# Two conditioned layers: multi-head softmax attention, then linear attention

A Trainium2 kernel in raw Bass, and a series of changes to it. Each change is traced through the code, then its result is given.

The kernel runs a masked 16-head softmax attention layer and an 8-head linear attention layer over two batches of 1024 tokens, each layer closed by a normalisation modulated by the conditioning and an output projection. The main loop has `STEPS` = 128 steps: the tensor engine makes scores in `sT`, the scalar engine exponentiates them into `prob`, and the tensor engine accumulates values in `acc`. The loop's other matmuls are keys: the row maxima come from `stream`, the rest (transposes, projections) have a slot in `at`, two slots to a step, and all share the three banks `B8[5:8]`. `place` gives each key a ready count raised by the tensor engine and a done count raised by the scalar or vector engine that empties its bank. Every engine walks its own list built from the same placement, and explicit semaphores are all that orders one engine against another.

## The inputs

The reference program's inputs, by name, type and shape:

~~~text
x: float32 [2, 1024, 256]
cond_2048: float32 [2, 512]
mask_BxS_ff1: float32 [2, 1024]
mask_BxSx1_fk1: float32 [2, 1024, 1]
L0_cond_norm_w: float32 [256]
L0_cond_norm_b: float32 [256]
L0_cond_q_w: float32 [256, 256]
L0_cond_q_b: float32 [256]
L0_cond_k_w: float32 [256, 256]
L0_cond_k_b: float32 [256]
L0_cond_v_w: float32 [256, 256]
L0_cond_v_b: float32 [256]
L0_cond_emb_w: float32 [512, 512]
L0_cond_emb_b: float32 [512]
L0_cond_sb_norm_w: float32 [256]
L0_cond_sb_norm_b: float32 [256]
L0_cond_out_w: float32 [256, 256]
L0_cond_out_b: float32 [256]
L1_cond_ln_w: float32 [256]
L1_cond_ln_b: float32 [256]
L1_cond_Wq: float32 [256, 256]
L1_cond_bq: float32 [256]
L1_cond_Wk: float32 [256, 256]
L1_cond_bk: float32 [256]
L1_cond_Wv: float32 [256, 256]
L1_cond_bv: float32 [256]
L1_cond_W_emb: float32 [512, 512]
L1_cond_b_emb: float32 [512]
L1_cond_ln2_w: float32 [256]
L1_cond_ln2_b: float32 [256]
L1_cond_W_out: float32 [256, 256]
L1_cond_b_out: float32 [256]
~~~

## The kernel

This version passes the check below. Parts that the changes do not touch are left out, as marked.

~~~python
from contextlib import ExitStack
from dataclasses import dataclass
import numpy as np
import concourse.bass as bass
from concourse import mybir
@dataclass(frozen=True)
class Unit:
    bank: object
    ready: object
    ready_at: int
    done: object
    done_at: int
    former: object
def two_layer_conditioned_attention(
    nc: bass.Bass,
    x, cond, mask0, mask1,
    norm_w, norm_b, q_w, q_b, k_w, k_b, v_w, v_b, emb_w, emb_b, sb_norm_w, sb_norm_b, out_w, out_b,
    ln_w, ln_b, Wq, bq, Wk, bk, Wv, bv, W_emb, b_emb, ln2_w, ln2_b, W_out, b_out,
    out,
):
    F32, F32R = mybir.dt.float32, mybir.dt.float32r
    ALU, ACT, AX = mybir.AluOpType, mybir.ActivationFunctionType, mybir.AxisListType
    B, T, D = x.shape
    P = 128
    NT = T // P
    KC = D // P
    HALF = 512
    NH = T // HALF
    H0, H1 = 16, 8
    DH0, DH1 = D // H0, D // H1
    GH = 4
    GC = GH * DH0
    HG = H0 // GH
    G = B * HG
    E = cond.shape[1]
    EC = E // P
    EPS = 1e-5
    BIG = 1e6
    PARTS = 2
    PIECES = 3
    TILE = P // 2
    ROW_MASK = PIECES * DH0
    ROW_MAX = ROW_MASK + PARTS
    ROWS = ROW_MAX + PARTS
    SLOTS = 3
    VW = DH0 + 1
    SUBS = G * NH
    STEPS = SUBS * NT
    QT = HALF // P
    MAXES = GH * QT * NH
    AHEAD = MAXES + 8
# ... lines 52 to 54 left out
    COL = dict(zip(names, np.concatenate([[0], np.cumsum(sizes)[:-1]]).astype(int).tolist()))
    LAYERS = 4 * B * NH
    NV, NV0 = sum(sizes), COL["sb_w"]
    ctx = ExitStack()
    with ctx:
        def sb(name, shape, dt=F32):
            return ctx.enter_context(nc.sbuf_tensor(name, shape, dt))
        def sem(name):
            return ctx.enter_context(nc.semaphore(name))
# ... lines 64 to 111 left out
        def by_tile(flat):
            return flat.rearrange("p (t d) -> p t d", d=D)
        def by_channel(flat):
            return flat.rearrange("p (k n) -> p k n", k=KC)
        TD = NT * D
# ... lines 117 to 127 left out
        sT = [ctx.enter_context(nc.psum_tensor(f"sT{i}", [P, 2 * HALF], F32)) for i in range(2)]
        single = [ctx.enter_context(nc.psum_tensor(f"bank{i}", [P, HALF], F32)) for i in range(4, 8)]
        B8 = [sT[i // 2][:, (i % 2) * HALF:(i % 2 + 1) * HALF] for i in range(4)] + [t[:, :] for t in single]
        acc = B8[4]
        x_in = [sem(f"x_in{i}") for i in range(6)]
        vec_in, vec2_in, wqk_in, wv_in, row_in, wo_in, m16_in, embw_in, w1_in = (sem(n) for n in ("vec_in", "vec2_in", "wqk_in", "wv_in", "row_in", "wo_in", "m16_in", "embw_in", "w1_in"))
        mrow_in, mask_out, rows_in, braw_in, cmax_in, stored = (sem(n) for n in ("mrow_in", "mask_out", "rows_in", "braw_in", "cmax_in", "stored"))
        q_in = [sem(f"q_in{i}") for i in range(SLOTS)]
        k_in = [sem(f"k_in{i}") for i in range(HG)]
        parts_out = [sem(f"parts_out{i}") for i in range(2)]
        ident_ready, half_ready, ones_ready, one_ready, zero_ready, bhi_ready, brow_ready, blocks_ready, vone_ready, biased, mrow_ready = (sem(n) for n in ("ident_ready", "half_ready", "ones_ready", "one_ready", "zero_ready", "bhi_ready", "brow_ready", "blocks_ready", "vone_ready", "biased", "mrow_ready"))
        vecT_ready, cols_ready, msplit, mparts_ready, acc_ready = (sem(n) for n in ("vecT_ready", "cols_ready", "msplit", "mparts_ready", "acc_ready"))
        stat_ready, aggr_ready, var_ready, sqrt_ready, pow_ready, shift_ready = (sem(n) for n in ("stat_ready", "aggr_ready", "var_ready", "sqrt_ready", "pow_ready", "shift_ready"))
        pow_first = sem("pow_first")
        kinds = [(kind, b, h) for kind in ("in0", "mid0", "in1", "mid1") for b in range(B) for h in range(NH)]
        z_ready = {key: sem("z_%s_%d_%d" % key) for key in kinds}
        silu_ready = {key: sem("silu_%s_%d_%d" % key) for key in kinds if key[0][:3] == "mid"}
        hi_ready, neg_ready, csplit, crow_ready = (sem(n) for n in ("hi_ready", "neg_ready", "csplit", "crow_ready"))
        sT_ready, exp_done, pv_done, yT_ready, rden_ready = (sem(n) for n in ("sT_ready", "exp_done", "pv_done", "yT_ready", "rden_ready"))
        scond_ready, emb_ready, mod_step, mod_ready = (sem(n) for n in ("scond_ready", "emb_ready", "mod_step", "mod_ready"))
        kmax_ready, kexp_ready, rk_ready, qmax_ready, qsub_ready, qexp_ready, qsum_ready, rq_ready = (sem(n) for n in ("kmax_ready", "kexp_ready", "rk_ready", "qmax_ready", "qsub_ready", "qexp_ready", "qsum_ready", "rq_ready"))
        pro_ready, pro_act, pro_dve = sem("pro_ready"), sem("pro_act"), sem("pro_dve")
        ring_ready, ring_act, ring_dve = sem("ring_ready"), sem("ring_act"), sem("ring_dve")
        end_ready, end_act, end_dve = sem("end_ready"), sem("end_act"), sem("end_dve")
        mask_rows = nc.dram_tensor("mask_rows", [B, PARTS, T], F32, kind="Internal").ap()
        stack_rows = nc.dram_tensor("stack_rows", [G, P, PIECES, T], F32, kind="Internal").ap()
        ON_ACT = {"T", "v", "values", "kT", "qT", "emb"}
        stream = [("max", s, m) for s in range(SUBS) for m in range(MAXES)]
        def maxima(k, p):
            at = AHEAD + 4 * k + 2 * p
            return stream[at:at + 2]
        SMALL = {"T", "kT", "qT", "att", "embT"}
        at = {}
        for s in range(SUBS - 1):
            at["y", s] = 2 * NT * (s + 1) + 2
            at["neg", s + 1] = 2 * NT * (s + 1) - 3
        def put(keys, first):
            held = set(at.values())
            spot = 2 * first
            for key in keys:
                while spot in held or (key[0] not in SMALL and spot % 2 == 0):
                    spot += 1
                at[key] = spot
                spot += 1
            return (spot + 1) // 2
        layer_at = {}
        def layer_norm(kind, b, h, first):
            layer_at[kind, b, h] = first
            return put([("T", kind, b, h, kc) for kc in range(KC)], first + 3)
        def layer_end(kind, b, h, first):
            return put([(kind, b, 2 * h + i) for i in range(2)], first)
        def projections(b, h, first):
            first = put([("keys", b, h, kc) for kc in range(KC)], first)
            first = put([("queries", b, 2 * h + i) for i in range(2)], first)
            return put([("values", b, 2 * h + i) for i in range(2)], first)
        last = put([("T", "in0", 1, h, kc) for h in range(NH) for kc in range(KC)], 1)
        last = put([("emb", 0), ("emb", 1)], last)
        last = put([("qk", 1, 0, n) for n in range(NH)], last)
        last = put([("embT", 0), ("embT", 1)], last)
        last = put([("qk", 1, hg, n) for hg in range(1, HG) for n in range(NH)], last)
        last = put([("v", 1, s) for s in range(4)], last)
        for h in range(NH):
            last = layer_norm("mid0", 0, h, NT * HG * (h + 1) + 2)
            last = layer_end("out0", 0, h, last + 1)
            last = layer_norm("in1", 0, h, last)
            last = projections(0, h, last)
            if h == 0:
                put([("qT", 0, h, kc) for kc in range(KC)], last + 1)
        last = put([("kT", 0, i) for i in range(4)], max(last, at["keys", 0, 1, 1] // 2 + 4))
        last = put([("qT", 0, 1, kc) for kc in range(KC)], last)
        last = put([("att", 0, kc) for kc in range(KC)], last)
        last = put([("y1", 0, s) for s in range(4)], last)
        layer_norm("mid1", 0, 0, last)
        last = layer_norm("mid1", 0, 1, last)
        first = layer_end("out1", 0, 0, last + 1)
        first = layer_norm("mid0", 1, 0, max(first - 3, NT * HG * 3 + 2))
        last = layer_end("out1", 0, 1, last + 3)
        first = layer_end("out0", 1, 0, first + 1)
        first = layer_norm("in1", 1, 0, first)
        projections(1, 0, max(first, last))
        pe_at, act_at, dve_mid, dve_at = ({k: [] for k in range(STEPS + 2)} for _ in range(4))
        begins = {key: i // 2 for key, i in sorted(at.items(), key=lambda item: item[1])}
        for key, k in begins.items():
            assert k < STEPS
            pe_at[k].append(key)
            if key[0] == "qk":
                act_at[k].append(key)
                dve_mid[k + 1].append(key)
            elif key[0] in ON_ACT:
                act_at[k].append(key)
            else:
                dve_at[k].append(key)
            if key[0] == "keys" and key[2] == NH - 1 and key[1] == 0:
                act_at[k + 1].append(("kexp", key[1], key[3]))
            if key[0] == "queries":
                act_at[k + 1].append(("qexp", key[1], key[2]))
            if key[0] == "queries" and key[2] % 2:
                dve_at[k + 2].append(("qsum", key[1], key[2] // 2))
        dve_at[begins["values", 0, 3] + 2].append(("recips", 0))
        for (kind, b, h), k in layer_at.items():
            for i in range(QT):
                (dve_mid if i < 2 else dve_at)[k].append(("stats", kind, b, h, i))
            dve_mid[k + 1].append(("aggr", kind, b, h))
            if kind == "mid0" or (kind == "mid1" and h == 1):
                for hh in ([h] if kind == "mid0" else range(NH)):
                    act_at[begins["T", kind, b, h, 1]].append(("silu", kind, b, hh))
        def dve_step(k):
            if k >= STEPS:
                return dve_mid[k] + dve_at[k]
            return maxima(k, 0) + dve_mid[k] + maxima(k, 1) + dve_at[k]
        LNS = [("in0", b, h) for b in range(B) for h in range(NH)]
        LNS += [key[1:] for k in range(STEPS + 2) for key in dve_step(k) if key[0] == "aggr"]
        on_pool = LNS[NH:]
        LNS += [("mid0", B - 1, 1), ("in1", B - 1, 1), ("mid1", B - 1, 0), ("mid1", B - 1, 1)]
        LN = {key: i for i, key in enumerate(LNS)}
        def layer_before(key):
            same = [other for other in LNS[:LN[key]] if other[2] == key[2]]
            return same[-1] if same else None
        pro_first = [("T", "in0", 0, h, kc) for h in range(NH) for kc in range(KC)]
        pro_first += [("qk", 0, hg, n) for hg in range(3) for n in range(NH)]
        pro_rest = [("qk", 0, 3, n) for n in range(NH)] + [("v", 0, s) for s in range(4)]
        pe_beside, dve_beside = [], []
        for i in range(AHEAD):
            pe_beside.append(stream[i])
            if i % 4 == 3 and i // 4 < len(pro_rest):
                pe_beside.append(pro_rest[i // 4])
            if i == MAXES + 3:
                pe_beside.append(("neg", 0))
            dve_beside.append(stream[i])
            if i % 4 == 1 and 1 <= i // 4 <= NH:
                dve_beside.append(pro_rest[i // 4 - 1])
            if i == MAXES + 3:
                dve_beside.append(("neg", 0))
        b = B - 1
        end_order = [("T", "mid0", b, 1, kc) for kc in range(KC)] + [("out0", b, s) for s in (2, 3)]
        end_order += [("T", "in1", b, 1, kc) for kc in range(KC)] + [("keys", b, 1, kc) for kc in range(KC)]
        end_order += [("queries", b, s) for s in (2, 3)] + [("values", b, s) for s in (2, 3)]
# ... lines 265 to 268 left out
        end_order += [("out1", b, s) for s in range(4)]
        act_end = [("T", "mid0", b, 1, kc) for kc in range(KC)] + [("T", "in1", b, 1, kc) for kc in range(KC)]
        act_end += [("kexp", b, kc) for kc in range(KC)] + [("qexp", b, s) for s in (2, 3)]
        act_end += [("values", b, s) for s in (2, 3)] + [key for key in end_order if key[0] in ("qT", "kT")]
        act_end += [("T", "mid1", b, h, kc) for h in range(NH) for kc in range(KC)]
        def dve_layer(kind, h):
            return [("stats", kind, b, h, i) for i in range(QT)] + [("aggr", kind, b, h), ("z", kind, b, h)]
        dve_end = dve_layer("mid0", 1)
        for s in (2, 3):
            dve_end += [("out0", b, s)] + [("stats", "in1", b, 1, 2 * s - QT + i) for i in range(2)]
        dve_end += [("aggr", "in1", b, 1), ("z", "in1", b, 1)] + [("keys", b, 1, kc) for kc in range(KC)] + [("queries", b, s) for s in (2, 3)]
        dve_end += [("qsum", b, 1), ("recips", b)] + [("att", b, kc) for kc in range(KC)]
        dve_end += [("y1", b, 0), ("y1", b, 1)] + dve_layer("mid1", 0) + [("y1", b, 2), ("y1", b, 3)] + dve_layer("mid1", 1)
        dve_end += [("out1", b, s) for s in range(4)]
        unit = {}
        def place(order, banks, ready, on_act, on_dve, done_act, done_dve, taken=None):
            nth = {key: i + 1 for seq in (on_act, on_dve) for i, key in enumerate(seq)}
            held = [None] * len(banks)
            for i, key in enumerate(order):
                j = i % len(banks)
                if taken is not None:
                    j = min(range(len(banks)), key=lambda x: -len(order) if held[x] is None else taken[held[x]])
                former, held[j] = held[j], key
                unit[key] = Unit(banks[j], ready, i + 1, done_act if key[0] in ON_ACT else done_dve, nth[key], unit.get(former))
        pro_order = pro_first + pro_rest
        in_ring = [key for key in pe_beside if key[0] in ("max", "neg")]
        for k in range(STEPS):
            in_ring += maxima(k, 0) + maxima(k, 1) + pe_at[k]
        in_ring.append(("y", SUBS - 1))
        whole = set(in_ring)
        dve_order = [key for key in dve_beside if key in whole]
        act_order, taken = [], {key: i - len(dve_order) for i, key in enumerate(dve_order)}
        for k in range(STEPS + 2):
            now = [key for key in dve_step(k) if key in whole]
            also = [key for key in act_at[k] if key in whole and key[0] in ON_ACT]
            for j, key in enumerate(now + also):
                taken[key] = 16 * k + j
            dve_order += now
            act_order += also
        dve_order.append(("y", SUBS - 1))
        taken["y", SUBS - 1] = 16 * (STEPS + 2)
        place(pro_order, B8[0:4], pro_ready, [key for key in pro_order if key[0] in ON_ACT], [key for key in pro_order if key[0] == "qk"], pro_act, pro_dve)
        place(in_ring, B8[5:8], ring_ready, act_order, dve_order, ring_act, ring_dve, taken)
        place(end_order, B8[0:8], end_ready, [key for key in act_end if key in end_order], [key for key in dve_end if key in end_order], end_act, end_dve)
        def cell(m):
            return m // 4 % 2, m % 2, m // 8, m // 2 % 2
        def where(k):
            s, c = divmod(k, NT)
            return s, c
        def group(s):
            b, hg = s // (HG * NH), s % HG
            return b, s // HG % NH, hg, b * HG + hg
        block = ctx.enter_context(nc.Block())
        def tiles(ap):
            return ap.rearrange("b (t p) d -> p (b t) d", p=P)
        def loads(eng, name, src, n, dst, base, done):
            at_row = COL[name] - base
            eng.dma_start(dst[at_row:at_row + n, :], src.rearrange("(r p) -> r p", p=P)).then_inc(done, 16)
        @block.sync
        def _(sp):
# ... lines 329 to 344 left out
            for two in range(2):
                rows = slice(two * TILE + ROW_MASK, two * TILE + ROW_MAX)
                sp.dma_start(qs[rows, :, :, :].rearrange("r s c x -> r s (c x)").bitcast(F32), one.to_broadcast([PARTS, SLOTS, T])).then_inc(rows_in, 16)
                rows = slice(two * TILE + ROW_MAX, two * TILE + ROWS)
                sp.dma_start(ks[rows, :, :, :].rearrange("r g c x -> r (g c) x").bitcast(F32), one.to_broadcast([PARTS, HG * 2, T])).then_inc(rows_in, 16)
            sp.wait_ge(mask_out, 16 * B)
            for two in range(2):
                rows = slice(two * TILE + ROW_MASK, two * TILE + ROW_MAX)
                sp.dma_start(ks[rows, :, :, :].rearrange("r g c x -> r (g c) x").bitcast(F32), mask_rows[0].unsqueeze(1).to_broadcast([PARTS, HG * 2, T])).then_inc(rows_in, 16)
            for at_row in (0, 32):
                for i, src in enumerate((v_b, bq, bv)):
# ... lines 356 to 361 left out
            def store_parts(g):
                last = unit["qk", g // HG, g % HG, NH - 1]
                sp.wait_ge(last.done, last.done_at)
                for side, both, single in ((1, 0, 2), (0, 1, 0)):
                    rows = slice(side * GC, (side + 1) * GC)
                    sp.dma_start(stack_rows[g, rows, both:both + 2, :], parts[rows, g % 2, :, :]).then_inc(parts_out[g % 2], 16)
                    sp.dma_start(stack_rows[g, rows, single, :], parts[rows, g % 2, 0, :]).then_inc(parts_out[g % 2], 16)
            def load_keys(g):
                if g >= HG:
                    sp.wait_ge(sT_ready, 2 * NT * (g + 1))
                sp.wait_ge(parts_out[g % 2], 16 * 4 * (g // 2 + 1))
                for two in range(2):
                    src = stack_rows[g, GC + two * GC // 2:GC + (two + 1) * GC // 2, :, :].rearrange("(c p) r n -> (p r) c n", c=2)
                    sp.dma_start(ks[two * TILE:two * TILE + ROW_MASK, g % HG, :, :].bitcast(F32), src).then_inc(k_in[g % HG], 16)
                    if g >= HG:
                        sp.dma_start(ks[two * TILE + ROW_MASK:two * TILE + ROW_MAX, g % HG, :, :].bitcast(F32),
                                     mask_rows[g // HG].unsqueeze(1).to_broadcast([PARTS, 2, T])).then_inc(k_in[g % HG], 16)
            def load_queries(s):
                b, n, hg, g = group(s)
                if s >= SLOTS:
                    sp.wait_ge(sT_ready, 2 * NT * (s - SLOTS + 1))
                for two in range(2):
                    src = stack_rows[g, two * GC // 2:(two + 1) * GC // 2, :, n * HALF:(n + 1) * HALF].rearrange("(c p) r n -> (p r) c n", c=2)
                    sp.dma_start(qs[two * TILE:two * TILE + ROW_MASK, s % SLOTS, :, :].bitcast(F32), src).then_inc(q_in[s % SLOTS], 16)
            def load_max(s):
                sp.wait_ge(crow_ready, s + 1)
                per = PARTS * GH * QT // 2
                for two in range(2):
                    sp.dma_start(qs[two * TILE + ROW_MAX:two * TILE + ROWS, s % SLOTS, :, :].rearrange("r c n -> r (c n)").bitcast(F32),
                                 crows[two * per:(two + 1) * per, s % 2, :]).then_inc(cmax_in, 16)
            def load_mrow(b):
                if b > 0:
                    last = unit["att", b - 1, KC - 1]
                    sp.wait_ge(last.ready, last.ready_at)
                sp.dma_start(mrow, mask1[b].rearrange("t o -> (t o)").partition_broadcast(P)).then_inc(mrow_in, 16)
            def store(b, half):
                last = unit["out1", b, half * 2 + 1]
                sp.wait_ge(last.done, last.done_at)
                at_tile = b * NT + half * NT // 2
                sp.dma_start(tiles(out)[:, at_tile:at_tile + NT // 2, :], xs[:, at_tile:at_tile + NT // 2, :]).then_inc(stored, 16)
# ... lines 402 to 418 left out
            for i, src in enumerate((Wq, Wk, Wv, W_out)):
                sp.dma_start(w1[:, i], src.rearrange("(k p) c -> p k c", p=P)).then_inc(w1_in, 16)
            for k in range(STEPS):
                for g in range(HG, G):
                    if k == begins["qk", 1, g % HG, 1] + 2:
                        store_parts(g)
                s, c = where(k)
                if c == NT - 2 and s + 1 < SUBS:
                    load_max(s + 1)
                if c == 0 and SLOTS <= s + 2 < SUBS:
                    load_queries(s + 2)
                if c == 0 and HG <= s - 1 < G:
                    load_keys(s - 1)
                if k == begins["embT", 1] + 2:
# ... lines 433 to 443 left out
        def _(pool):
            pool.memset(ident[:, :], 0.0).then_inc(ident_ready, 1)
            pool.memset(neghalf[:, :], -0.5)
            pool.memset(ones[:, :].bitcast(F32), 1.0).then_inc(ones_ready, 1)
            pool.memset(prob[0:PARTS, 0, 0:2, :], 1.0).then_inc(one_ready, 1)
            pool.wait_ge(ident_ready, 1)
            pool.wait_ge(one_ready, 1)
            pool.affine_select(out=ident[:, :], in_=ident[:, :], compare_op=ALU.not_equal, fill=1.0, base=0,
                               pattern=[[-1, P]], channel_multiplier=1).then_inc(ident_ready, 1)
            pool.memset(brow[:, :, :].bitcast(F32), 0.0).then_inc(zero_ready, 1)
            pool.memset(vp[:, :, :, :, DH0:VW].rearrange("p b t h o -> p (b t h) o"), 1.0).then_inc(vone_ready, 1)
            pool.memset(blocks[:, :], 0.0).then_inc(blocks_ready, 1)
            for j in range(P // DH1):
                pool.wait_ge(blocks_ready, 1 + j)
                pool.memset(blocks[j * DH1:(j + 1) * DH1, j * DH1:(j + 1) * DH1], 1.0).then_inc(blocks_ready, 1)
            pool.wait_ge(blocks_ready, 1 + P // DH1)
            def source(kind, b, t):
                if kind == "mid0":
                    return y_all[:, b, t, :]
                return q1[:, t, :] if kind == "mid1" else xs[:, b * NT + t, :]
            def power(key):
                L = LN[key]
                pool.wait_ge(var_ready, L + 1)
                pool.tensor_tensor(rstd[:, L, :], var[:, L, :], neghalf[:, :], op=ALU.pow).then_inc(pow_ready, 1)
            def normalise(key):
                power(key)
                kind, b, h = key
                L = LN[key]
                pool.wait_ge(pow_ready, L - NH + 1)
                pool.tensor_tensor(shift[:, L, :], nmean[:, L, :], rstd[:, L, :], op=ALU.mult).then_inc(shift_ready, 1)
                pool.wait_ge(shift_ready, on_pool.index(key) + 1)
                gone = unit[("T", *layer_before(key), KC - 1)]
                pool.wait_ge(gone.ready, gone.ready_at)
                for i in range(QT):
                    t = h * QT + i
                    pool.tensor_scalar(z[:, t, :], source(kind, b, t), rstd[:, L, i:i + 1], shift[:, L, i:i + 1], op0=ALU.mult, op1=ALU.add).then_inc(z_ready[key], 1)
            def add_bias(kind, b, row):
                for h in range(NH):
                    pool.wait_ge(z_ready[kind, b, h], QT)
                pool.tensor_tensor(xs[:, b * NT:(b + 1) * NT, :], xs[:, b * NT:(b + 1) * NT, :],
                                   bias_rows[:, row:row + 1, :].to_broadcast([P, NT, D]), op=ALU.add).then_inc(biased, 1)
            def mask_row(b):
                pool.wait_ge(mrow_in, 16 * (b + 1))
                pool.tensor_scalar(mrow, mrow, 1.0, BIG, op0=ALU.subtract, op1=ALU.mult).then_inc(mrow_ready, 1)
            for key in on_pool:
                normalise(key)
                if key == ("in0", 1, 1):
                    pool.wait_ge(row_in, 16 * 2)
                    add_bias("in0", 0, 0)
                    add_bias("in0", 1, 0)
                if key == ("mid0", 0, 0):
                    mask_row(0)
                if key == ("in1", 0, 1):
# ... lines 497 to 504 left out
        def _(act):
            def col(name, i):
                return cols[:, COL[name] + i:COL[name] + i + 1]
            def mod(kind, b, kc):
                l = int(kind == "mid1")
                if kind == "in0":
                    return col("norm_w", kc), col("norm_b", kc)
                if kind == "in1":
                    return col("ln_w", kc), col("ln_b", kc)
                return modA[:, l, kc, b:b + 1], modB[:, l, kc, b:b + 1]
            def take(key, ending=False):
                kind, b = key[0], key[1]
                if kind == "silu":
                    h = key[3]
                    last = unit[("T", *key[1:], KC - 1)]
                    act.wait_ge(last.done, last.done_at)
                    there = hT[:, :, h * HALF:(h + 1) * HALF]
                    act.activation(there, there, ACT.Silu).then_inc(silu_ready[key[1:]], 1)
                    return
                if kind == "kexp":
                    kc = key[2]
                    act.wait_ge(kmax_ready, b * KC + kc + 1)
                    act.activation(kE[:, kc, :], kE[:, kc, :], ACT.Exp, bias=kmax[:, b, kc:kc + 1], accum_out=ksum[:, b, kc:kc + 1]).then_inc(kexp_ready, 1)
                    return
                if kind == "qexp":
                    s = key[2]
                    act.wait_ge(qsub_ready, b * 4 + s + 1)
                    act.activation(q1[:, 2 * s:2 * s + 2, :], q1[:, 2 * s:2 * s + 2, :], ACT.Exp).then_inc(qexp_ready, 1)
                    return
                u = unit[key]
                act.wait_ge(u.ready, u.ready_at)
                if kind == "T":
                    name, bb, h, kc = key[1:]
                    scale, bias = mod(name, bb, kc)
                    if name[:3] == "mid" and kc == 0:
                        act.wait_ge(mod_ready, 2)
                    func = ACT.Silu if ending and name[:3] == "mid" else ACT.Identity
                    act.activation(hT[:, kc, h * HALF:(h + 1) * HALF], u.bank, func, scale=scale, bias=bias).then_inc(u.done, 1)
                elif kind == "qk":
                    hg, n = key[2], key[3]
                    g = b * HG + hg
                    if g >= 2 and n == 0:
                        act.wait_ge(parts_out[g % 2], 16 * 4 * (g // 2))
                    act.activation(parts[:, g % 2, 0, n * HALF:(n + 1) * HALF].bitcast(F32R), u.bank, ACT.Identity, bias=col("qk_b", hg)).then_inc(hi_ready, 1)
                elif kind == "v":
                    for i in range(2):
                        t = 2 * key[2] + i
                        last = act.activation(vp[:, b, t, :, 0:DH0], u.bank[:, i * D:(i + 1) * D].rearrange("p (h c) -> p h c", c=DH0), ACT.Copy,
                                              scale=col("mask0", b * NT + t))
                    last.then_inc(u.done, 1)
                elif kind == "emb":
                    act.activation(erow[:, key[1], :], u.bank[0:B, :], ACT.Copy).then_inc(u.done, 1)
                elif kind == "values":
                    for i in range(2):
                        t = 2 * key[2] + i
                        last = act.activation(v1[:, t, :], u.bank[:, i * D:(i + 1) * D], ACT.Copy, scale=col("mask1", b * NT + t))
                    last.then_inc(u.done, 1)
                elif kind == "kT":
                    i = key[2]
                    act.activation(kN[:, 2 * i:2 * i + 2, :].rearrange("p t d -> p (t d)"), u.bank, ACT.Copy).then_inc(u.done, 1)
                elif kind == "qT":
                    n, kc = key[2:]
                    act.activation(qT[:, kc, n * HALF:(n + 1) * HALF], u.bank, ACT.Copy).then_inc(u.done, 1)
            def rows(name, src, n):
                loads(act, name, src, n, vecs, 0, vec_in)
            act.dma_start(m16[:, :], mask0.rearrange("b (t p) -> (b t) p", p=P)).then_inc(m16_in, 16)
            rows("norm_w", norm_w, KC)
            rows("norm_b", norm_b, KC)
            for side, src in enumerate((q_b, k_b)):
                act.dma_start(vecs[COL["qk_b"]:COL["qk_b"] + HG, side * GC:(side + 1) * GC],
                              src.rearrange("(g c) -> g c", c=GC)).then_inc(vec_in, 16)
            rows("mask0", mask0.rearrange("b t -> (b t)"), B * NT)
            for h in range(NH):
                act.wait_ge(var_ready, h + 1)
                act.activation(rstd[:, h, :], var[:, h, :], ACT.Sqrt).then_inc(sqrt_ready, 1)
            act.wait_ge(cols_ready, 1)
            for key in pro_first:
                take(key)
            act.wait_ge(cols_ready, 2)
            act.activation(scond[:, :, :], cols[:, COL["cond"]:COL["cond"] + B * EC], ACT.Silu).then_inc(scond_ready, 1)
            for key in pro_rest:
                take(key)
            def exponential(k, u):
                s, c = where(k)
                act.wait_ge(sT_ready, 2 * k + u + 1)
                if u == 0 and k >= 2:
                    act.wait_ge(pv_done, k - 1)
                act.activation(prob[:, c % 2, 2 * u:2 * u + 2, :].rearrange("p j n -> p (j n)"), sT[u][:, :], ACT.Exp).then_inc(exp_done, 1)
            def copy_values(s):
                act.wait_ge(pv_done, NT * (s + 1))
                act.activation(yT[:, s % 2, :], acc, ACT.Copy).then_inc(yT_ready, 1)
            for k in range(STEPS):
                s, c = where(k)
                exponential(k, 0)
                exponential(k, 1)
                if c == 0 and s > 0:
                    copy_values(s - 1)
                for key in act_at[k]:
                    take(key)
            for key in act_at[STEPS] + act_at[STEPS + 1]:
                take(key)
            copy_values(SUBS - 1)
# ... lines 607 to 609 left out
        def _(pe):
            def hT_there(kind, b, h):
                key = (kind, b, h)
                if kind[:3] == "mid" and ("T", *key, 0) in whole:
                    pe.wait_ge(silu_ready[key], 1)
                else:
                    last = unit[("T", *key, KC - 1)]
                    pe.wait_ge(last.done, last.done_at)
            def by_rows(o, w, s, row=None):
                last = None
                for i in range(2):
                    tokens = slice((2 * s + i) * P, (2 * s + i + 1) * P)
                    for kc in range(KC):
                        last = pe.matmul(o[:, i * D:(i + 1) * D], hT[:, kc, tokens], w[:, kc, :], start=(kc == 0), stop=(kc == KC - 1 and row is None))
                    if row is not None:
                        last = pe.matmul(o[:, i * D:(i + 1) * D], ones[:, :], brow[:, row, :], start=False, stop=True)
                return last
            def fill(key):
                kind, u = key[0], unit[key]
                o, last = u.bank, None
                if u.former is not None:
                    pe.wait_ge(u.former.done, u.former.done_at)
                if kind == "max":
                    s, m = key[1:]
# ... lines 634 to 724 left out
            def scores(k, u):
                s, c = where(k)
                b, n, hg, g = group(s)
                if u == 0 and c == 0:
                    pe.wait_ge(cmax_in, 32 * (s + 1))
                if k > 0:
                    pe.wait_ge(exp_done, 2 * (k - 1) + u + 1)
                for two in range(2):
                    rows = slice(two * TILE, two * TILE + ROWS)
                    last = pe.matmul(sT[u][:, two * HALF:(two + 1) * HALF], ks[rows, hg, u, c * P:(c + 1) * P],
                                     qs[rows, s % SLOTS, u, :], start=True, stop=True)
                last.then_inc(sT_ready, 1)
            def values(k):
                s, c = where(k)
                b, n, hg, g = group(s)
                pe.wait_ge(exp_done, 2 * k + 2)
                if c == 0:
                    if s > 0:
                        pe.wait_ge(yT_ready, s)
                    else:
                        pe.wait_ge(acc_ready, 1)
                        pe.wait_ge(vone_ready, 1)
                    done = unit["v", b, 3]
                    pe.wait_ge(done.done, done.done_at)
                for u in range(2):
                    for two in range(2):
                        j = 2 * two + u
                        last = pe.matmul(acc[32 * j:32 * j + VW, :], vp[:, b, c, hg * GH + j, :], prob[:, c % 2, 2 * u + two, :],
                                         start=(c == 0), stop=(c == NT - 1), skip_group_check=True)
                last.then_inc(pv_done, 1)
# ... lines 755 to 765 left out
            for key in pro_order[-4:]:
                pe.wait_ge(unit[key].done, unit[key].done_at)
            for k in range(STEPS):
                for key in maxima(k, 0):
# ... lines 770 to 779 left out
            fill(("y", SUBS - 1))
            pe.wait_ge(exp_done, 2 * STEPS)
            pe.wait_ge(ring_dve, len(dve_order))
            pe.wait_ge(ring_act, len(act_order))
# ... lines 784 to 786 left out
        def _(dve):
            counted = []
            def source(kind, b, t):
                if kind == "mid0":
                    return y_all[:, b, t, :]
                return q1[:, t, :] if kind == "mid1" else xs[:, b * NT + t, :]
            def layer_stats(kind, b, h, i):
                L, t = LN[kind, b, h], h * QT + i
                if kind == "in0":
                    dve.wait_ge(x_in[t // 2 if b == 0 else 4 + h], 16)
                else:
                    former = {"mid0": ("y", (b * NH + h) * HG + HG - 1), "in1": ("out0", b, t // 2), "mid1": ("y1", b, t // 2)}[kind]
                    dve.wait_ge(unit[former].done, unit[former].done_at)
                dve.bn_stats(stats[:, L, i, :], source(kind, b, t)).then_inc(stat_ready, 1)
                counted.append((kind, b, h, i))
            def aggregate(kind, b, h):
                L = LN[kind, b, h]
                dve.wait_ge(stat_ready, len(counted))
                for i in range(QT):
                    dve.bn_aggr(mv[:, L, i, :], stats[:, L, i, :]).then_inc(aggr_ready, 1)
                dve.wait_ge(aggr_ready, QT * (L + 1))
                dve.tensor_scalar(nmean[:, L, :], mv[:, L, :, 0], -1.0, 0.0, op0=ALU.mult, op1=ALU.add)
                dve.tensor_scalar_add(var[:, L, :], mv[:, L, :, 1], EPS).then_inc(var_ready, 1)
            def normalise(kind, b, h):
                L = LN[kind, b, h]
# ... lines 812 to 815 left out
                else:
                    dve.wait_ge(pow_ready, L - NH + 1)
                    gone = unit[("T", *layer_before((kind, b, h)), KC - 1)]
                    dve.wait_ge(gone.ready, gone.ready_at)
                for i in range(QT):
                    t = h * QT + i
                    dve.tensor_scalar(z[:, t, :], source(kind, b, t), mv[:, L, i, 0:1], rstd[:, L, i:i + 1], op0=ALU.subtract, op1=ALU.mult).then_inc(z_ready[kind, b, h], 1)
            def by_col(name, n):
                return cols[:, COL[name]:COL[name] + n].unsqueeze(2).to_broadcast([P, n, B])
            def modulations():
                dve.wait_ge(emb_ready, 2)
                for l, (w, bias) in enumerate((("sb_w", "sb_b"), ("ln2_w", "ln2_b"))):
                    for dst, name in ((modA, w), (modB, bias)):
                        dve.scalar_tensor_tensor(out=dst[:, l], in0=emb[:, l, 0:KC, :], scalar=1.0, in1=by_col(name, KC), op0=ALU.add, op1=ALU.mult).then_inc(mod_step, 1)
                dve.wait_ge(mod_step, 4)
                for l in range(2):
                    dve.tensor_tensor(modB[:, l], modB[:, l], emb[:, l, KC:2 * KC, :], op=ALU.add).then_inc(mod_ready, 1)
            def heads(o):
                return o.rearrange("p (h c) -> p h c", c=DH1)
            def take(key):
# ... lines 836 to 858 left out
                if kind == "max":
                    s, m = key[1:]
                    c, two, t, half = cell(m)
                    r = (two * 2 + c) * QT + t
                    dve.tensor_reduce(halfmax[:, s % 2, r, half:half + 1], o, axis=AX.X, op=ALU.max, negate=True).then_inc(u.done, 1)
                    if m == MAXES - 1:
                        dve.wait_ge(u.done, u.done_at)
# ... lines 866 to 907 left out
                elif kind == "keys":
# ... lines 909 to 914 left out
                    if n == NH - 1:
                        dve.wait_ge(u.done, u.done_at)
                        dve.tensor_reduce(kmax[:, b, kc:kc + 1], kE[:, kc, :], axis=AX.X, op=ALU.max, negate=True).then_inc(kmax_ready, 1)
                elif kind == "queries":
                    s = key[2]
                    mx = qmax[:, b, 2 * s:2 * s + 2].rearrange("p t h o -> p (t h) o")
                    dve.tensor_reduce(mx, heads(o), axis=AX.X, op=ALU.max).then_inc(qmax_ready, 1)
                    dve.wait_ge(qmax_ready, 4 * b + s + 1)
                    dve.tensor_tensor(q1[:, 2 * s:2 * s + 2, :].rearrange("p t (h c) -> p (t h) c", c=DH1), heads(o), mx.to_broadcast([P, 2 * H1, DH1]), op=ALU.subtract).then_inc(u.done, 1)
# ... lines 924 to 976 left out
_INS = ["x", "cond_2048", "mask_BxS_ff1", "mask_BxSx1_fk1",
# ... lines 978 to 981 left out
def kernel(**inputs):
# ... lines 983 to 986 left out
    for name in _INS:
        a = np.ascontiguousarray(inputs[name])
        arrays[f"in_{name}"] = a
        args.append(nc.dram_tensor(f"in_{name}", a.shape, mybir.dt.from_np(a.dtype), kind="ExternalInput").ap())
    shape = arrays["in_x"].shape
    args.append(nc.dram_tensor("out_x", shape, mybir.dt.float32, kind="ExternalOutput").ap())
# ... lines 993 to 996 left out
~~~

## The check

Each version is built for the chip and then run in the instruction-level simulator with its race detector on. The run must end, and the outputs must be finite and agree with the reference within bounds. A version can fail by a data race (a PSUM bank conflict among them), a semaphore race, a deadlock, NaN or inf, wrong values, a read of memory that it has not written, or a refusal by the build. The simulator fills memory that was never written with NaN and refuses most reads of bytes that still belong to an earlier tile.

## Change 1, to the kernel above

~~~diff
--- before.py
+++ after.py
@@ -187,7 +187,7 @@
         last = put([("qk", 1, hg, n) for hg in range(1, HG) for n in range(NH)], last)
         last = put([("v", 1, s) for s in range(4)], last)
         for h in range(NH):
-            last = layer_norm("mid0", 0, h, NT * HG * (h + 1) + 2)
+            last = layer_norm("mid0", 0, h, NT * HG * (h + 1) + 1)
             last = layer_end("out0", 0, h, last + 1)
             last = layer_norm("in1", 0, h, last)
             last = projections(0, h, last)
~~~

The change starts `layer_norm("mid0", 0, h, ...)` one step earlier in the schedule, which also moves whatever is placed after it. Two things are to be checked: whether the vector queue takes the `("y", ...)` key that `layer_stats` waits for before reaching that wait, and whether each `z_ready` that the earlier `("T", "mid0", 0, h, kc)` fills need can be reached without those fills.

For h = 0, `layer_stats` waits on `("y", 3)`. Its slot is 2*8*4+2 = 66, step 33, so it is appended to `dve_at[33]`. The new start is 32+1 = 33, which puts stats 0 and 1 in `dve_mid[33]`. `dve_step` returns `maxima(k, 0) + dve_mid[k] + maxima(k, 1) + dve_at[k]`, so both stats precede the key.

`dve_order` counts 41 keys from `dve_beside`, 132 maxima of steps 0 to 32, 3 `y`, 4 `neg`, 8 `qk` and 2 `embT`, 190 in all. `maxima(33, 0)` brings `ring_dve` to 192. `maxima(33, 1)` would give 193 and 194, and `("y", 3)` gives 195, the awaited value. All three are vector instructions behind the wait, and the Trainium skill's PSUM page calls that queue strict FIFO. The vector engine waits for itself, and the tensor engine stops once a bank needs 193.

For `z_ready`, pool's `normalise` waits on `("T", "in0", 1, 0, 1)`, slot 3, and on `var_ready`. Neither needs the `mid0` fills at slots 72 and 73, but `aggregate` sits behind the stalled stats, so `var_ready` stops too.

Verdict: it deadlocks.

Result: the version deadlocked.

~~~text
DeadlockException: Deadlock detected!
simulate(): machine quiescent with 54 timeline(s) still parked — deadlock:
  core 0 I-188: parked on SemWait { wait: SyncWait { sync_type: semaphore, id: 180, ant_name: Some("crow_ready"), wait_mode: sem_ge_imm, wait_value: Some(6), wait_reg: None }, receive_overhead_ns: 0 }
  core 0 I-2330: parked on DeviceAcquire { device: Engine { engine: PE, component: WAIT_STAGE }, role: OTHER, parts: DeviceParts { mask: 65535, mode: 0 } }
  core 0 I-2330: parked on SemWait { wait: SyncWait { sync_type: semaphore, id: 203, ant_name: Some("ring_dve"), wait_mode: sem_ge_imm, wait_value: Some(193), wait_reg: None }, receive_overhead_ns: 29 }
  core 0 I-2332: parked on DeviceAcquire { device: Engine { engine: PE, component: WAIT_STAGE }, role: OTHER, parts: DeviceParts { mask: 65535, mode: 0 } }
[cut]
~~~

## Change 2, to the kernel above

This one passes the check and is taken as given; a later change starts from it.

~~~diff
--- before.py
+++ after.py
@@ -200,7 +200,7 @@
         layer_norm("mid1", 0, 0, last)
         last = layer_norm("mid1", 0, 1, last)
         first = layer_end("out1", 0, 0, last + 1)
-        first = layer_norm("mid0", 1, 0, max(first - 3, NT * HG * 3 + 2))
+        first = layer_norm("mid0", 1, 0, max(first - 3, NT * HG * 3 + 1))
         last = layer_end("out1", 0, 1, last + 3)
         first = layer_end("out0", 1, 0, first + 1)
         first = layer_norm("in1", 1, 0, first)
~~~

## Change 3, on top of change 2

~~~diff
--- before.py
+++ after.py
@@ -187,7 +187,7 @@
         last = put([("qk", 1, hg, n) for hg in range(1, HG) for n in range(NH)], last)
         last = put([("v", 1, s) for s in range(4)], last)
         for h in range(NH):
-            last = layer_norm("mid0", 0, h, NT * HG * (h + 1) + 2)
+            last = layer_norm("mid0", 0, h, NT * HG * (h + 1) + 1)
             last = layer_end("out0", 0, h, last + 1)
             last = layer_norm("in1", 0, h, last)
             last = projections(0, h, last)
@@ -544,7 +544,7 @@
                     hg, n = key[2], key[3]
                     g = b * HG + hg
                     if g >= 2 and n == 0:
-                        act.wait_ge(parts_out[g % 2], 16 * 4 * (g // 2))
+                        act.wait_ge(parts_out[g % 2], 16 * 5 * (g // 2))
                     act.activation(parts[:, g % 2, 0, n * HALF:(n + 1) * HALF].bitcast(F32R), u.bank, ACT.Identity, bias=col("qk_b", hg)).then_inc(hi_ready, 1)
                 elif kind == "v":
                     for i in range(2):
~~~

The change starts `layer_norm("mid0", 0, h, ...)` one step earlier and raises the per-group count in the scalar engine's wait on `parts_out` from four DMAs to five. Two things are to be checked: whether the vector queue takes the needed `("y", ...)` key before `layer_stats` waits for it, and whether the `store_parts` calls free to run before that wait raise `parts_out` to its threshold.

`("y", 3)` has slot 66, step 33, and lies in `dve_at[33]`. The start of 33 puts the first two stats in `dve_mid[33]`, which `dve_step` runs earlier. That is a fault: the vector queue would wait for its own later entry. It is not met first, because the tensor engine's step loop stands behind waits on `pro_order[-4:]`, the `v` keys, which the scalar engine takes after `pro_first`.

In `pro_first` the scalar engine takes four `qk` keys of groups 0 and 1, then `("qk", 0, 2, 0)`. There g = 2, so it waits for `parts_out[0]` at 16*5*1 = 80. `store_parts(0)` issues four DMAs of 16, giving 64. The next even group, `store_parts(2)`, first waits for `pro_dve` at 6, the place of `("qk", 0, 2, 1)`; the count is 4.

That store moves piece 0, written by the scalar engine, on `pro_dve` alone, so the vector step follows `hi_ready`. `hi_ready` is 4, and its fifth increment is the activation behind the wait. Scalar waits for sync, sync for vector, vector for scalar.

Verdict: it deadlocks.

Result: the version deadlocked.

~~~text
DeadlockException: Deadlock detected!
simulate(): machine quiescent with 12 timeline(s) still parked — deadlock:
  Core 0: DVE waits for ACT, ACT waits for SP, SP waits for DVE.
  Core 0: DVE is stuck at I-4840 (TensorScalarPtr, kernel.py:893): hi_ready (Sem177) is 4 and must be >= 5. ACT I-461 (Activation, kernel.py:548) would add 1, but ACT is stuck at it; 11 more instructions would add to it.
  Core 0: ACT is stuck at I-461 (Activation, kernel.py:548): parts_out0 (Sem128) is 64 and must be >= 80. SP I-112 (DMACopy, kernel.py:367) would add 16, but SP is stuck at it; 11 more instructions would add to it.
  Core 0: SP is stuck at I-112 (DMACopy, kernel.py:367): pro_dve (Sem200) is 4 and must be >= 6. DVE I-4840 (TensorScalarPtr, kernel.py:893) would add 1, but DVE is stuck at it; 3 more instructions would add to it.
[cut]
~~~

## Change 4, to the kernel above

~~~diff
--- before.py
+++ after.py
@@ -144,6 +144,7 @@
         silu_ready = {key: sem("silu_%s_%d_%d" % key) for key in kinds if key[0][:3] == "mid"}
         hi_ready, neg_ready, csplit, crow_ready = (sem(n) for n in ("hi_ready", "neg_ready", "csplit", "crow_ready"))
         sT_ready, exp_done, pv_done, yT_ready, rden_ready = (sem(n) for n in ("sT_ready", "exp_done", "pv_done", "yT_ready", "rden_ready"))
+        ctanh_ready, tanh_ready = sem("ctanh_ready"), sem("tanh_ready")
         scond_ready, emb_ready, mod_step, mod_ready = (sem(n) for n in ("scond_ready", "emb_ready", "mod_step", "mod_ready"))
         kmax_ready, kexp_ready, rk_ready, qmax_ready, qsub_ready, qexp_ready, qsum_ready, rq_ready = (sem(n) for n in ("kmax_ready", "kexp_ready", "rk_ready", "qmax_ready", "qsub_ready", "qexp_ready", "qsum_ready", "rq_ready"))
         pro_ready, pro_act, pro_dve = sem("pro_ready"), sem("pro_act"), sem("pro_dve")
@@ -188,7 +189,7 @@
         last = put([("v", 1, s) for s in range(4)], last)
         for h in range(NH):
             last = layer_norm("mid0", 0, h, NT * HG * (h + 1) + 2)
-            last = layer_end("out0", 0, h, last + 1)
+            last = layer_end("out0", 0, h, last + 2)
             last = layer_norm("in1", 0, h, last)
             last = projections(0, h, last)
             if h == 0:
~~~

The change allocates two semaphores, `ctanh_ready` and `tanh_ready`, and places `layer_end("out0", 0, h, ...)` one step later, with whatever is placed after it. Two things are to be checked: whether the added semaphores fit and no wait depends on them, and whether every moved key still begins before `STEPS`, in an order that lets each wait be met and each `hT` reader finish before its overwrite.

The printed `sem(...)` calls allocate 107 semaphores and the diff makes 109. The Trainium skill's overview gives a NeuronCore 256. Both names first appear in this diff, whose other changed line does not use them, so no wait can depend on them.

`("out0", 0, 0)` and `("out0", 0, 1)` land on slots 81 and 83, steps 40 and 41. `in1` then starts at 42, so its stats follow both in the vector list. For h = 1 the slots are 145 and 147, steps 72 and 73, with `in1` at 74. The `y1` keys take steps 91, 92, 93 and 95, before `mid1` at 96. `mid0` of batch 1 starts at max(102, 98) = 102, after `("y", 11)` at 97. The last key, a `values`, has slot 243, step 121, below 128.

For `hT`, `("T", "in1", 0, 0, kc)` has slots 90 and 91, behind the `out0` readers. The scalar engine overwrites only after `act.wait_ge(u.ready, u.ready_at)`, and the skill's TensorE page says matmuls complete in program order. Every such reader has finished by then. The later overwrites keep that order: the `T` keys of `mid1` take slots 198 to 201, behind `values` at 169; those of `mid0` of batch 1 take 211 and 212, behind `out1` at 207 and 209; and those of its `in1` take 227 and 228, behind `out0` at 217 and 219.

Verdict: it passes the check.

Result: the version passed the check.
